# A change to a kernel

A Trainium2 kernel in raw Bass. Each change is traced through the code before it is run; then its result is given, and at the end why.

## The inputs

From the reference program:

~~~python
kernel_name = 'mk_decoder_preln_d1_seqx_r4_41ae4d'
~~~

The reference program's inputs, by name, type and shape:

~~~text
x: float32 [8, 512, 256]
ctx_1024: float32 [8, 64, 256]
mask_SxS2_ik1: int32 [512, 64]
L0_attn_w_q: float32 [16, 64, 256]
L0_attn_w_k: float32 [16, 64, 256]
L0_attn_w_v: float32 [16, 64, 256]
L0_attn_w_o: float32 [1024, 256]
L0_xattn_Wq: float32 [256, 256]
L0_xattn_bq: float32 [256]
L0_xattn_Wk: float32 [256, 256]
L0_xattn_bk: float32 [256]
L0_xattn_Wv: float32 [256, 256]
L0_xattn_bv: float32 [256]
L0_ffn_w1_w: float32 [1024, 256]
L0_ffn_w1_s: float32 [1024]
L0_ffn_w2_w: float32 [1024, 256]
L0_ffn_w2_s: float32 [1024]
L0_ffn_h1_w: float32 [1024, 1024]
L0_ffn_h1_s: float32 [1024]
L0_ffn_h2_w: float32 [1024, 1024]
L0_ffn_h2_s: float32 [1024]
L0_ffn_w3_w: float32 [256, 1024]
L0_ffn_w3_s: float32 [256]
~~~

## The kernel

This version passes the check below. Parts that the changes do not touch are left out, as marked.

~~~python
import concourse.bass as bass
from concourse import mybir
from contextlib import ExitStack
B, T, C, H = 8, 512, 256, 16
NT = 4
NEG = -1e30
EPS = 1e-5
NG, NP = B * H, B * H // 2
FIRST_BYTE = 16512
class Waits:
    def __init__(self, e):
        self.e, self.at = e, {}
    def wait_ge(self, sem, n):
        if n > self.at.get(sem.name, 0):
            self.at[sem.name] = n
            self.e.wait_ge(sem, n)
# ... lines 17 to 180 left out
        if kind in ("ls", "lc", "rs", "ln0", "ln2", "tt2", "rows", "rows_high", "rows_low"):
# ... lines 182 to 187 left out
BY_BLOCK = 2
def later():
    ln = ("lsum", "lpow", "lnorm")
    def xs(b):
# ... lines 192 to 200 left out
    def also(b, at):
        n = b + 1
        out = []
        if n < B:
            first = 1 if b == 0 else 0
# ... lines 206 to 227 left out
    for b in range(B):
        if b == B - 1:
            o.append(("flag", 1))
        if b:
            for m in range(8):
                o += [(k, b, m) for k in ("g", "u", "silu", "hm")]
                if b == B - 1 and m == 2:
                    o += [("ft", 1), ("fm", 1)]
                if m:
                    o += [("hh", b, m - 1), ("hl", b, m - 1)]
                if b == B - 1 and m in (3, 5):
# ... lines 239 to 245 stand in the diff
            elif (b, m) == (0, 1):
                o += [("h", 0, 1)] + also(0, ("h", 1)) + [("gelu", 0, 1), ("hst", 0, 1), ("big", 16)]
            elif (b, m) == (0, 3):
                o += [("h", 0, 3), ("ft", 0), ("fm", 0), ("gelu", 0, 3), ("hst", 0, 3)] + also(0, ("h", 3))
            else:
                o += [(k, b, m) for k in ("h", "gelu", "hst")] + also(b, ("h", m))
            if b == 0 and m == 2:
                o.append(("flag", 0))
            if 0 < b < 6 and m < 2:
                o.append(("look", 2 * b - 2 + m))
# ... lines 256 to 278 stand in the diff
         for engine in BATCH}
for _engine in ORDER:
    ORDER[_engine] += later()
def counted(engine, *kinds):
    seq = [i for i in ORDER[engine] if i[0] in kinds]
    return {i[1:] if len(kinds) == 1 else i: n + 1 for n, i in enumerate(seq)}
def program(nc, A, out):
    RMAX = bass.bass_isa.ReduceOp.max
    f32, f32r, i32 = mybir.dt.float32, mybir.dt.float32r, mybir.dt.int32
    ACT, ALU, AX = mybir.ActivationFunctionType, mybir.AluOpType, mybir.AxisListType
    root = ExitStack()
    x1_d = nc.dram_tensor("x1_scratch", (B, T, C), f32, kind="Internal").ap()
# ... lines 291 to 296 stand in the diff
    x2_v = x2_d.rearrange("b (t p) c -> b p t c", p=128)
    out_v = out.rearrange("b (t p) c -> b p t c", p=128)
    def sem(name):
        return root.enter_context(nc.semaphore(name))
    def at(kb, name, shape, dt=f32):
        return nc.alloc_sbuf_tensor_at(name, shape, dt, offset=FIRST_BYTE + round(1024 * kb))
    psum = [root.enter_context(nc.psum_tensor(f"bank{i}", [128, 512], f32)) for i in range(8)]
    ident = at(0, "ident", [128, 128])
    half = at(0.5, "half", [128, NT])
    small = at(0.53125, "lnsmall", [128, NT, 9])
    stats = [at(0.6875 + 0.09375 * i, f"stats{i}", [128, 24]) for i in range(4)]
# ... lines 308 to 314 stand in the diff
    Wq = at(L, "Wq", [128, 2, 2, 1024], f32r)
    Wk = at(L + 16, "Wk", [128, 2, 2, 1024], f32r)
    Wv = at(L + 32, "Wv", [128, 2, 2, 1024], f32r)
    Vb = [at(L + k, f"V{i}", [128, NT, 4, 256], f32r) for i, k in enumerate((48, 148))]
    XTb = [at(L + 64 + 8 * i, f"XT{i}", [128, 2, 2, 512], f32r) for i in range(2)]
    xn = at(L + 80, "xn", [128, NT, 256])
# ... lines 321 to 330 left out
    w1 = at(L, "w1", [128, 2, 2, 1024], f32r)
    w2 = at(L + 16, "w2", [128, 2, 2, 1024], f32r)
# ... lines 333 to 337 left out
    mi = mneg[:, :].bitcast(i32)
    bvb = at(L + 46, "bvb", [128, 256])
    bqf = at(L + 47, "bqf", [128, 256])
    kT = at(L + 48, "kT", [128, 2, 2, 512], f32r)
# ... lines 342 to 348 stand in the diff
    qf = [at(L + 88 + 2 * i, f"qf{i}", [128, 512]) for i in range(2)]
    xs = [at(L + k, f"xs{i}", [128, NT, 256]) for i, k in enumerate((84, 118))]
    xns = at(L + 80, "xns0", [128, NT, 256])
# ... lines 352 to 354 left out
    pf = [at(L + 108 + 2 * i, f"pf{i}", [128, 4, 128]) for i in range(2)]
# ... lines 356 to 359 left out
    s3b = at(L + 117, "s3b", [128, 256])
    go = at(L + 122, "go", [128, 1024])
    hw = [at(L + k, f"hw{m}", [128, 2, 1024], f32r) for m, k in enumerate((148, 156, 128, 136, 164, 172, 180, 188))]
    Hb = [at(L + k, f"Hb{m}", [128, 2, 512], f32r) for m, k in enumerate((32, 36, 40, 48, 52, 56, 60, 144))]
# ... lines 364 to 369 stand in the diff
    s_x1st = [sem("s_x1st0"), sem("s_x1st1")]
    s_ald = [sem(f"s_ald{k}") for k in range(7)]
    s_x0 = sem("s_x0")
# ... lines 373 to 389 left out
    def part(w, i, c, a, b):
# ... lines 391 to 394 left out
    for name, W, scale, c, a, b, k in (
# ... lines 396 to 399 left out
        src = A[name].rearrange("p (k f) -> p k f", k=2)
        src = src[:, :, a:b] if c is None else src[:, c, a:b]
        t = stage[k].rearrange("p (k f) -> p k f", k=2) if c is None else stage[k][:, 0:b - a]
        apieces.append((src, part(W, 0, c, a, b), part(W, 1, c, a, b), scale, t, k))
    for c in range(2):
        cs = slice(c * 1024, c * 1024 + 1024)
        apieces.append((A["wo"][:, cs], flat(Wo, 0)[:, cs], flat(Wo, 1)[:, cs], 1.0, stage[5 + c], 5 + c))
    again = {7: 3, 8: 5, 9: 6}
# ... lines 408 to 419 stand in the diff
            use, turn = (turn % 8,), turn + 1
        else:
            continue
        banks[item] = [psum[k] for k in use]
        earlier[item] = [user[k] for k in use if user[k] is not None]
        for j, k in enumerate(use):
            user[k] = (item, j)
    bank = {item: b[0] for item, b in banks.items()}
    def read_done(item, j):
# ... lines 429 to 436 left out
        if kind in ("k", "q"):
# ... lines 438 to 454 left out
        if kind in ("xs", "xsr"):
# ... lines 456 to 465 left out
            return s_h, 8 * n + a[1] + 1
        if kind == "ft":
# ... lines 468 to 476 stand in the diff
        return banks[item]
    def keep_warm(e, out, n):
        for _ in range(n):
# ... lines 480 to 503 left out
    def pe_attention(e, w):
# ... lines 505 to 515 left out
        def rows(b, j):
# ... lines 517 to 522 left out
        def project(P, kind):
            b, fs = P // 8, slice(P % 8 * 128, P % 8 * 128 + 128)
            W, X = (Wk if kind == "k" else Wq), XTb[b % 2]
# ... lines 526 to 593 left out
        def copy(dst, src, scale=1.0):
            return e.activation(dst, src, ACT.Copy, scale=scale)
# ... lines 596 to 630 left out
        def minus(dst, a, b):
            return e.tensor_tensor(dst, a, b.bitcast(f32), ALU.subtract)
# ... lines 633 to 707 left out
            e.tensor_tensor_reduce(P_tile(P, i, a), banks["S", P, max(i, 1)][a][:, slice(*S_COLS[i])], cmask[:, 512 - n:512], -1.0, 3.0e38,
                                   ALU.add, ALU.min, stats[P % 4][:, k:k + 1]).then_inc(s_max, 1)
# ... lines 710 to 761 left out
    def sp_attention(e, w):
        def piece(j):
            src, hi, lo, scale, tile, k = apieces[j]
# ... lines 765 to 796 left out
    s_xtt, s_xtv, s_xts, s_xtd = sem("s_xtt"), sem("s_xtv"), sem("s_xts"), sem("s_xtd")
    s_xk, s_xkf, s_xkhi, s_xklo = sem("s_xk"), sem("s_xkf"), sem("s_xkhi"), sem("s_xklo")
    s_xf, s_xfhi, s_xflo = sem("s_xf"), sem("s_xfhi"), sem("s_xflo")
    s_bq, s_bqhi, s_bqlo, s_xc, s_xcf = sem("s_bq"), sem("s_bqhi"), sem("s_bqlo"), sem("s_xc"), sem("s_xcf")
    s_xv, s_xvf, s_xvhi, s_xvlo = sem("s_xv"), sem("s_xvf"), sem("s_xvhi"), sem("s_xvlo")
    s_xsc, s_xsT, s_xd = sem("s_xsc"), sem("s_xsT"), sem("s_xd")
    s_xS, s_xmask, s_xe, s_xr = sem("s_xS"), sem("s_xmask"), sem("s_xe"), sem("s_xr")
    s_xpT, s_xphi, s_xplo = sem("s_xpT"), sem("s_xphi"), sem("s_xplo")
    s_xo, s_xacc2, s_x2st = sem("s_xo"), sem("s_xacc2"), sem("s_x2st")
    s_gu, s_silu, s_h = sem("s_gu"), sem("s_silu"), sem("s_h")
    s_hhi, s_hlo = [sem("s_hhi0"), sem("s_hhi1")], sem("s_hlo")
# ... lines 808 to 818 stand in the diff
    halves = [rowtile[:, a:a + 512] for a in (0, 512)]
    wholes = {"A": (stA[:, :], 4), "B": (stB[:, :], 5), "F": (go[:, :], 6), "C": (stC[:, :], 7)}
    ct = A["ctxT"].rearrange("p k n -> p (k n)")
    for src, dst, cs, k in ((ct, ctr, 0, 0), (ct, ctr, 1, 1), (A["xwk"], XWk, 0, 0), (A["xwq"], XWq, 0, 1),
                            (A["xwv"], XWv, 0, 0)):
        c = slice(cs * 512, cs * 512 + 512)
        pieces.append((src[:, c], fl4(dst, 0)[:, c], fl4(dst, 1)[:, c], halves[k], k))
    for W, n, tiles in ((w1, "w1", "BA"), (w2, "w2", "BA")):
        for k in range(2):
            cs = slice(k * 1024, k * 1024 + 1024)
# ... lines 829 to 837 left out
    T_P0 = max(n for (P, _), n in T_at.items() if P == NP - 2)
    def split_done(js):
        for j in js:
            yield s_lo2, j + 1
# ... lines 842 to 857 stand in the diff
        return s_xtd, 64 * (b - BY_BLOCK + 1)
    def xt_rows(b, which, j):
        if b < BY_BLOCK:
            return bank["xt", b, which, j][:, :]
# ... lines 862 to 873 left out
        on = m in POOL_HI
        return s_hhi[0 if on else 1], (3 if on else 5) * b + len([i for i in range(m + 1) if (i in POOL_HI) == on])
    def pe_rest(e, w, steps):
        low = e.alloc_register("low_parts")
# ... lines 878 to 890 left out
        def hidden(out, src, m, ready, new=None, scores_of=0):
            for c in range(8):
                cs = slice(c * 128, c * 128 + 128)
                if c == 4 and scores_of:
                    scores_by_rows(scores_of)
                w.wait_ge(*ready(c))
                e.matmul(out[:, :], hw[m][:, 0, cs], src(0, c), start=c == 0, stop=False)
                if c < 7:
                    e.matmul(out[:, :], hw[m][:, 0, cs], src(1, c), start=False, stop=False)
            if new is not None:
                look_up(new)
            with e.If_ne(low, 0):
                for c in range(8):
                    e.matmul(out[:, :], hw[m][:, 1, c * 128:c * 128 + 128], src(0, c), start=False, stop=False)
            return e.matmul(out[:, :], hw[m][:, 0, 896:1024], src(1, 7), start=False, stop=True)
        for item in ORDER["PE"]:
# ... lines 907 to 1000 left out
            elif kind in ("g", "u"):
# ... lines 1002 to 1004 left out
                W, js = (w1, W1) if kind == "g" else (w2, W2)
# ... lines 1006 to 1019 left out
                e.matmul(out[:, :], W[:, 0, 1, ms], XTs[:, 1, 1, :], start=False, stop=True).then_inc(s_gu, 1)
            elif kind == "h":
                b, m = a
                out, = claim(w, item)
                if b == 0:
                    for s in split_done((9 + m,)):
# ... lines 1026 to 1058 stand in the diff
        for item in ORDER["ACT"]:
            kind, *a = item
            if kind in steps:
                steps[kind](*a)
            elif kind == "fh":
                src, hi, lo, tile, k = pieces[a[0]]
# ... lines 1065 to 1067 left out
                copy(hi, tile).then_inc(s_hi2, 1)
            elif kind == "big":
                src, hi, lo, tile, k = pieces[a[0]]
                w.wait_ge(s_lo2, a[0] + 1)
                e.activation(tile, lo.bitcast(f32), ACT.Abs, accum_out=rmax[0][:, a[0] - 5:a[0] - 4]).then_inc(s_big, 1)
            elif kind == "xkh":
                w.wait_ge(s_xkf, a[0] + 1)
                w.wait_ge(s_av, 2 * (NP - 4))
                copy(kT[:, 0, a[0], :], qf[a[0]][:, :]).then_inc(s_xkhi, 1)
            elif kind == "xvh":
                w.wait_ge(s_xvf, a[0] + 1)
                w.wait_ge(s_S, 3 * NP)
                copy(vT[:, a[0], 0, :], qf[a[0] % 2][:, 0:256]).then_inc(s_xvhi, 1)
            elif kind == "xth":
# ... lines 1082 to 1084 left out
                elif which:
                    w.wait_ge(s_xtv, b - BY_BLOCK + 1)
# ... lines 1087 to 1141 left out
            elif kind == "silu":
# ... lines 1143 to 1155 left out
                e.activation(gt[n % 3][:, :], bank["g", b, m][:, :], ACT.Silu,
                             scale=s1c[:, 0, m:m + 1]).then_inc(s_silu, 1)
            elif kind == "hh" and a[1] not in POOL_HI:
# ... lines 1159 to 1161 left out
                if b:
                    w.wait_ge(s_hid, 8 * b)
# ... lines 1164 to 1169 left out
                copy(Hb[m][:, 0, :], gt[n % 3][:, :]).then_inc(s_hhi[1], 1)
            elif kind == "gelu":
                b, m = a
                n = 8 * b + m
                w.wait_ge(s_hid, n + 1)
                w.wait_ge(s_hst[n % 2], 16 * (n // 2))
                if n < 2:
                    for s in staged_done((13,)):
                        w.wait_ge(*s)
                e.activation(go_[n % 2], bank["h", b, m][:, :], ACT.Gelu, scale=s1c[:, 2, m:m + 1]).then_inc(s_gelu, 1)
            elif kind == "w3":
                w.wait_ge(s_wl3[a[0]], 16)
# ... lines 1182 to 1207 stand in the diff
        for item in ORDER["DVE"]:
            kind, *a = item
            if kind in steps:
                steps[kind](*a)
            elif kind == "fl":
                src, hi, lo, tile, k = pieces[a[0]]
                w.wait_ge(s_hi2, a[0] + 1)
                minus(lo, tile, hi).then_inc(s_lo2, 1)
            elif kind == "mask":
# ... lines 1217 to 1219 left out
                e.tensor_scalar(mneg[:, :], m01[:, :], 1.0, 1e9, ALU.subtract, ALU.mult).then_inc(s_m01, 1)
            elif kind == "bqa":
                w.wait_ge(s_v, NP)
                w.wait_ge(s_cld[2], 16)
                for m in range(2):
                    e.tensor_scalar(bqf[:, m * 128:m * 128 + 128], ident[:, :], 0.0, bqk[:, 0, m:m + 1], ALU.mult,
                                    ALU.add).then_inc(s_bq, 1)
# ... lines 1227 to 1348 left out
            elif kind == "xpl":
                b = a[0]
                w.wait_ge(s_xphi, b + 1)
                if b == 0:
                    minus(pT[:, 1, :], bank["xpt", 0][:, :], pT[:, 0, :]).then_inc(s_xplo, 1)
                else:
                    me = own[b % 2]
                    minus(pT[own[1 - b % 2], 1, :], bank["xpt", b][me, :], pT[me, 0, :]).then_inc(s_xplo, 1)
            elif kind == "xoa":
                b, tt = a
                w.wait_ge(s_xs[0], 16 * (b + 1))
                w.wait_ge(s_xo, 2 * b + tt + 1)
# ... lines 1361 to 1366 left out
            elif kind == "hm":
# ... lines 1368 to 1370 left out
                w.wait_ge(s_gu, 2 * n + 2)
                w.wait_ge(s_silu, n + 1)
                w.wait_ge(s_cld[3], 16)
                e.scalar_tensor_tensor(g[:, :], bank["u", b, m][:, :], s1c[:, 1, m:m + 1], g[:, :], ALU.mult,
                                       ALU.mult).then_inc(s_h, 1)
            elif kind == "hl":
                b, m = a
                g = gt[(8 * b + m) % 3]
                w.wait_ge(*hhi_at(b, m))
                minus(Hb[m][:, 1, :], g[:, :], Hb[m][:, 0, :]).then_inc(s_hlo, 1)
            elif kind == "flag":
# ... lines 1382 to 1388 stand in the diff
                e.tensor_reduce(flags[:, 2 * i:2 * i + 1], r, AX.X, ALU.max).then_inc(s_found, 1)
            elif kind == "fm":
                w.wait_ge(s_ft, FLAGS.index(a[0]) + 1)
                e.tensor_reduce(flags[0:1, 2 * a[0] + 1:2 * a[0] + 2], bank["ft", a[0]][0:1, 0:128], AX.X, ALU.max).then_inc(s_flag, 1)
            elif kind == "look":
                k = a[0]
                bits = stA[:, :].bitcast(i32)
                w.wait_ge(s_look, 16 * (k + 1))
                e.tensor_scalar(bits, bits, 0xFFF, None, ALU.bitwise_and).then_inc(s_and, 1)
                w.wait_ge(s_and, k + 1)
                e.tensor_reduce(rmax[1][:, k:k + 1], bits, AX.X, ALU.max, apply_absolute_value=True).then_inc(s_rest, 1)
            elif kind == "w3":
# ... lines 1401 to 1432 stand in the diff
            if kind in steps:
                steps[kind](*a)
            elif kind == "pz":
                w.wait_ge(s_T, T_P0)
                for i in range(2):
                    e.memset(pf[i][:, :, :], 0.0).then_inc(s_pz, 1)
# ... lines 1439 to 1442 left out
            elif kind == "hh" and a[1] in POOL_HI:
# ... lines 1444 to 1446 left out
                if b:
                    w.wait_ge(s_hid, 8 * b)
                else:
                    w.wait_ge(s_xv, 4)
                    w.wait_ge(s_xf, 2)
                    w.wait_ge(s_xc, 1)
# ... lines 1453 to 1466 stand in the diff
            if kind == "xload":
                b = a[0]
# ... lines 1469 to 1476 left out
                e.dma_start(xs[i][:, :, :], x1_v[b]).then_inc(s_xs[i], 16)
# ... lines 1478 to 1481 left out
            elif kind == "ld":
                src, hi, lo, tile, k = pieces[a[0]]
# ... lines 1484 to 1487 left out
                e.dma_start(tile, src).then_inc(s_ld2[k], 16)
            elif kind == "mb":
                w.wait_ge(s_v, NP)
                e.dma_start(mi, A["mask"]).then_inc(s_cld[0], 16)
                e.dma_start(bvb[:, :], A["bv"].broadcast_to([128, 256])).then_inc(s_cld[1], 16)
# ... lines 1493 to 1500 left out
            elif kind == "td":
# ... lines 1502 to 1507 left out
                w.wait_ge(s_xtt, 4 * (b - BY_BLOCK + 1))
                e.dma_start(xt_d[b].rearrange("q p f -> p q f"), xtt[:, :, :]).then_inc(s_xts, 16)
                w.wait_ge(s_xts, 16 * (b - BY_BLOCK + 1))
# ... lines 1511 to 1513 left out
            elif kind == "xst":
                w.wait_ge(s_xacc2, 2 * a[0] + 2)
                e.dma_start(x2_v[a[0]], xs[0][:, :, :]).then_inc(s_x2st, 16)
            elif kind == "hst":
# ... lines 1518 to 1520 left out
                e.dma_start(h_d[b, m], go_[n % 2]).then_inc(s_hst[n % 2], 16)
            elif kind == "lookld":
# ... lines 1523 to 1527 left out
                e.dma_start(stA[:, :], looks[k]).then_inc(s_look, 16)
            elif kind == "w3":
                k = a[0]
                if k == 0:
                    w.wait_ge(s_rest, len(looks))
                else:
# ... lines 1534 to 1571 stand in the diff
            w.wait_ge(s_hst[i], 16 * 4 * B)
    with nc.Block() as block:
        @block.sync
        def _(e):
# ... lines 1576 to 1579 left out
        def _(e):
# ... lines 1581 to 1583 left out
        def _(e):
# ... lines 1585 to 1587 left out
        def _(e):
# ... lines 1589 to 1591 left out
        def _(e):
# ... lines 1593 to 1600 left out
    I = {k: np.asarray(v) for k, v in inputs.items()}
# ... lines 1602 to 1637 left out
~~~

## The check

Each version is built for the chip and then run in the instruction-level simulator with its race detector on. The run must end, and the outputs must be finite and agree with the reference within bounds. A version can fail by a data race, a semaphore race, a deadlock, NaN or inf, wrong values, a read of memory that it has not written, or a refusal by the build. The simulator fills memory that was never written with NaN and refuses most reads of bytes that still belong to an earlier tile.

## Change 1, to the kernel above

~~~diff
--- before.py
+++ after.py
@@ -239,7 +239,7 @@
                     o.append(("w3", m // 2 - 1))
             o += [("hh", b, 7), ("hl", b, 7)] + also(b, ("w", 7))
         if b == B - 1:
-            o += [("gfetch", 0, m) for m in range(4)] + [("wfetch", 0), ("wfetch", 1)]
+            o += [("src", 0, r) for r in ("11", "12", "22")] + [("wld", 0), ("wld", 1), ("src", 0, "21"), ("xg", 0), ("xg", 1)]
         for m in range(8):
             if (b, m) == (0, 0):
                 o += [("h", 0, 0)] + also(0, ("h", 0)) + [("gelu", 0, 0), ("hst", 0, 0), ("big", 15)]
@@ -256,23 +256,63 @@
             if (0 < b < 6 and m == 0) or (b < 5 and m == 2):
                 o.append(("lookld", look))
                 look += 1
+            if 1 <= b <= 4:
+                j = 2 * b - 2 + m // 4
+                o.append((("sumld", "sums", "sumst", "sumlook")[m % 4], j))
             if b == B - 1:
-                if m:
-                    o.append(("wsplit", m - 1))
-                    if m < 7:
-                        o.append(("wfetch", m + 1))
-                if 0 < m < 5:
-                    o += [("gsplit", 0, 2 * m - 2), ("gsplit", 0, 2 * m - 1)]
-                if m < 4:
-                    o.append(("gfetch", 0, m + 4))
-    o += [("wsplit", 7), ("use", 1)]
-    for b in range(B):
-        o.append(("xg", b))
-        o += [("gh", b, m) for m in range(8)]
-        if b + 1 < B:
-            for m in range(8):
-                o += [("gfetch", b + 1, m), ("gsplit", b + 1, m)]
-        o.append(("gout", b))
+                if m < 5:
+                    o.append(("wld", m + 2))
+                if 1 < m < 6:
+                    o += [(k, 0, 0, m - 2) for k in ("oh", "ol")]
+                if m == 6:
+                    o += [("tsum", 0, j, k) for j in range(3) for k in range(4)]
+    o.append(("use", 1))
+    for p in range(B // 2):
+        o += pair(p)
+    return o
+PRODUCTS = 7
+QUARTER = {1: 0, 4: 1, 5: 2, 6: 3}
+def pair(p):
+    o = []
+    last = p == B // 2 - 1
+    def after(i, m):
+        if i == 0:
+            return [("s1", p, m)]
+        if i == 1:
+            return [("c11", p, m)]
+        return [(("u2", "u3", "c21", "c22", "c12")[i - 2], p, m)]
+    def split(q, m):
+        return [("ge", p, q, m)] * (q > 0) + [("Gh", p, q, m), ("Gl", p, q, m)]
+    for i in range(PRODUCTS):
+        new = (p, i + 1) if i < PRODUCTS - 1 else (p + 1, 0)
+        for m in range(4):
+            o.append(("prod", p, i, m))
+            if new[0] < B // 2:
+                o += [("oh", *new, m), ("ol", *new, m)]
+            if m:
+                o += after(i, m - 1)
+            if m > 1 and i in QUARTER:
+                o += split(QUARTER[i], m - 2)
+        o += after(i, 3)
+        if i in QUARTER:
+            o += split(QUARTER[i], 2) + split(QUARTER[i], 3)
+        if i == 0:
+            if p:
+                o += [("go", p - 1, 3), ("of", 2 * p - 1), ("xg", 2 * p + 1)]
+            o += [("tsum", p, 3, k) for k in range(4)]
+        if i == 2:
+            o.append(("go", p, 0))
+        if 2 <= i <= 5 and not last:
+            o.append(("src", p + 1, ("11", "12", "22", "21")[i - 2]))
+        if i == 5:
+            if not last:
+                o += [("tsum", p + 1, j, k) for j in range(3) for k in range(4)]
+            o += [("go", p, 1), ("of", 2 * p)]
+            if not last:
+                o.append(("xg", 2 * p + 2))
+    o.append(("go", p, 2))
+    if last:
+        o += [("go", p, 3), ("of", 2 * p + 1)]
     return o
 LOOP = range(6)
 ORDER = {engine: steps(HEAD[engine]) + [i for c in LOOP for i in batch(engine, c)] + steps(TAIL[engine])
@@ -291,6 +331,7 @@
     x2_d = nc.dram_tensor("x2_scratch", (B, T, C), f32, kind="Internal").ap()
     xt_d = nc.dram_tensor("xt_scratch", (B, 4, 128, 256), f32, kind="Internal").ap()
     xa_d = nc.dram_tensor("xa_scratch", (B, 4, 128, 256), f32, kind="Internal").ap()
+    ws_d = nc.dram_tensor("ws_scratch", (7, 128, 2048), f32, kind="Internal").ap()
     h_d = nc.dram_tensor("h_scratch", (B, 8, 128, T), f32, kind="Internal").ap()
     x_in = A["x"].rearrange("b (t p) c -> b p t c", p=128)
     x1_v = x1_d.rearrange("b (t p) c -> b p t c", p=128)
@@ -308,7 +349,7 @@
     sm = at(1.0625, "sm0", [128, NT, 9])
     st = at(1.21875, "st0", [128, 12])
     flags = at(1.28125, "flags", [128, 8])
-    rmax = [at(1.375 + 0.0625 * i, f"rmax{i}", [128, 16]) for i in range(2)]
+    rmax = [at(1.3125, "rmax0", [128, 16]), at(1.375, "rmax1", [128, 32])]
     bqk = at(1.5, "bqk", [128, 2, 2])
     s1c = at(1.53125, "s1c", [128, 4, 8])
     L = 1.65625
@@ -342,7 +383,6 @@
     kq = at(L + 92, "kq", [128, 2, B, 2, 64], f32r)
     ctr = at(L + 56, "ctr", [128, 2, 2, 512], f32r)
     XTs = at(L + 64, "XTs0", [128, 2, 2, 512], f32r)
-    hx = [at(L + 64 + 2 * i, f"hx{i}", [128, 512]) for i in range(4)]
     stA = at(L + 76, "stageA", [128, 1024])
     bqr = at(L + 82, "bqr", [128, 2, 2, 128], f32r)
     stB = at(L + 72, "stageB", [128, 1024])
@@ -364,6 +404,15 @@
     gt = [at(L + k, f"gt{i}", [128, 512]) for i, k in enumerate((46, 126, 196))]
     kbias = at(L + 200, "kbias", [128, 512])
     stC = at(L + 202, "stageC", [128, 1024])
+    opb = [at(L + k, f"op{i}", [128, 4, 2, 512], f32r) for i, k in enumerate((0, 172))]
+    srcb = [at(L + k, f"src{i}", [128, 4, 512]) for i, k in enumerate((64, 16, 24, 72, 80))]
+    wset = [at(L + k, f"ws{i}", [128, 4, 4, 128], f32r) for i, k in enumerate((108, 198, 148, 156, 128, 136, 164))]
+    sA = at(L + 188, "sA", [128, 4, 512])
+    uB = at(L + 48, "uB", [128, 4, 512])
+    G = [at(L + k, f"G{i}", [128, 2, 512], f32r) for i, k in enumerate((32, 36, 40, 44, 56, 60, 144, 122))]
+    Gf = [at(L + k + 2, f"Gf{i}", [128, 512]) for i, k in enumerate((32, 36, 40, 44, 56, 60, 144, 122))]
+    xg = [at(L + k, f"xg{i}", [128, NT, 256]) for i, k in enumerate((118, 88))]
+    fout = [at(L + k, f"ft{i}", [128, 512]) for i, k in enumerate((126, 196))]
     s_const = sem("s_const")
     s_cld = [sem(f"s_cld{k}") for k in range(5)]
     s_xld = [sem(f"s_xld{k}") for k in range(3)]
@@ -408,12 +457,12 @@
     K_W, Q_W, V_W, O_W = (1, 5), (2, 7), (3, 8), 10
     STAGED = {(0, 0): 2, (0, 1): 3, (1, 0): 8, (1, 1): 5}
     banks, earlier = {}, {}
-    user, turn, turn_h = [None] * 8, 0, 0
+    user, turn = [None] * 8, 0
     for item in ORDER["PE"]:
-        if item[0] == "gh":
-            use, turn_h = (turn_h % 4,), turn_h + 1
-        elif item[0] == "gout":
-            use = (4, 5, 6, 7)
+        if item[0] == "prod":
+            use = (item[3],)
+        elif item[0] == "go" and item[2] in (0, 2):
+            use = (4, 5) if item[2] == 0 else (6, 7)
         elif item[0] in ("S", "T"):
             use, turn = (turn % 8, (turn + 1) % 8), turn + 2
         elif item[0] in ("rows", "k", "q", "v", "AV", "O", "xk", "xf", "xc", "xv", "xs", "xsr", "xpt", "xt", "xo", "ft", "g", "u", "h"):
@@ -468,9 +517,11 @@
             return s_flag, FLAGS.index(n) + 1
         if kind == "h":
             return s_gelu, 8 * n + a[1] + 1
-        if kind == "gh":
-            return s_gelu2, 8 * n + a[1] + 1
-        return s_fs, 2 * (4 * n + j) + 1
+        if kind == "prod":
+            if a[1] < 2:
+                return (s_s1, 4 * n + a[2] + 1) if a[1] == 0 else (s_ge, ge_at["c11", n, a[2]])
+            return s_add, add_at[("u2", "u3", "c21", "c22", "c12")[a[1] - 2], n, a[2]]
+        return s_fs, 4 * (2 * n + a[1] // 2) + 2 * j + 1
     def claim(w, item):
         for before, j in earlier[item]:
             w.wait_ge(*read_done(before, j))
@@ -808,11 +859,17 @@
     s_hid, s_gelu, s_hst = sem("s_hid"), sem("s_gelu"), [sem("s_hst0"), sem("s_hst1")]
     s_rest, s_found, s_ft, s_flag = sem("s_rest"), sem("s_found"), sem("s_ft"), sem("s_flag")
     s_look, s_and = sem("s_look"), sem("s_and")
-    s_hl, s_h2hi, s_h2lo = [sem(f"s_hl{k}") for k in range(8)], sem("s_h2hi"), sem("s_h2lo")
+    s_sld, s_sst, s_ssum, s_slook = sem("s_sld"), sem("s_sst"), sem("s_ssum"), sem("s_slook")
+    s_sand = sem("s_sand")
+    s_src, s_T2 = [sem(f"s_src{k}") for k in range(5)], sem("s_T2")
+    s_ws = [sem(f"s_ws{k}") for k in range(3)]
+    s_ohi, s_olo, s_pr = sem("s_ohi"), sem("s_olo"), sem("s_pr")
+    s_s1, s_add, s_ge = sem("s_s1"), sem("s_add"), sem("s_ge")
+    s_Ghi, s_Glo, s_go = sem("s_Ghi"), sem("s_Glo"), sem("s_go")
     s_wl3, s_w3hi, s_w3lo = [sem("s_wl3_0"), sem("s_wl3_1")], sem("s_w3hi"), sem("s_w3lo")
-    s_hid2, s_gelu2, s_ghi, s_glo = sem("s_hid2"), sem("s_gelu2"), sem("s_ghi"), sem("s_glo")
-    s_out, s_fs, s_xg = sem("s_out"), sem("s_fs"), sem("s_xg")
-    s_final = [sem(f"s_final{t}") for t in range(NT)]
+    s_out, s_fs = sem("s_out"), sem("s_fs")
+    s_xg = [sem(f"s_xg{k}") for k in range(2)]
+    s_final = [sem(f"s_final{t}") for t in range(4)]
     fl4 = lambda w, i: w[:, i].rearrange("p k f -> p (k f)")
     pieces = []
     rowtile = xns[:, :, :].rearrange("p t c -> p (t c)")
@@ -842,16 +899,37 @@
     def staged_done(js):
         for j in js:
             yield (s_big, j - 4) if j >= 5 else (s_lo2, j + 1)
-    Gb = [x[:, :, :, :].rearrange("p a k f -> p (a k f)").rearrange("p (c n) -> p c n", c=8) for x in (w1, w2)]
     w3f = [kq[:, :, :, :, :].rearrange("p a b k n -> p (a b k n)"), vT[:, :, :, :].rearrange("p a b n -> p (a b n)")]
     w3 = [x.rearrange("p (c n) -> p c n", c=8) for x in w3f]
-    hl = [t[:, :] for t in qf] + [t[:, :, :].rearrange("p t k -> p (t k)") for t in pf] + [t[:, :] for t in hx]
-    xnf = xns[:, :, :].rearrange("p t c -> p (t c)")
     xsf = xs[0][:, :, :].rearrange("p t c -> p (t c)")
-    ot = [xnf[:, 256 * t:256 * t + 256] for t in range(NT)]
     go_ = [go[:, 0:512], go[:, 512:1024]]
     stage3 = [stA[:, :], xsf]
     looks = [A["h2"][m] for m in range(8)] + [A["w3"][:, 0:1024], A["w3"][:, 1024:2048]]
+    SET = (0, 1, 2, 4, 6, 5, 3)
+    add_at, ge_at = counted("DVE", "u2", "u3", "c21", "c22", "c12"), counted("ACT", "c11", "ge")
+    def roles(p):
+        r = {"11": 0, "12": 1, "22": 2, "21": 3, "T3": 4}
+        for _ in range(p):
+            r = {"11": r["11"], "12": r["T3"], "22": r["21"], "21": r["12"], "T3": r["22"]}
+        return r
+    def loads(p, role):
+        at = roles(p)[role]
+        n = sum(roles(q)[x] == at for q in range(p + 1) for x in ("11", "12", "22", "21"))
+        return s_src[at], 16 * n
+    def operand(p, i):
+        r = roles(p)
+        return srcb[r[("11", "21", "11", "T3", "21", "12", "22")[i]]]
+    def made(p, i, k):
+        if i in (0, 1, 6):
+            return loads(p, ("11", "21")[i] if i < 2 else "22")
+        return s_T2, 16 * p + 4 * {2: 2, 3: 0, 4: 3, 5: 1}[i] + k + 1
+    def product_at(p, i, m):
+        return 28 * p + 4 * i + m + 1
+    def slot(p, q, m):
+        return 4 * (q % 2) + m
+    def slot_free(p, q):
+        n = (4 * p + q - 2) // 2 + 1
+        return (s_go, n) if q % 2 == 0 else (s_out, 2 * n)
     def ln_at(b, which):
         return 4 * LN.index((b, which))
     def moved(b):
@@ -1026,33 +1104,53 @@
                         w.wait_ge(*s)
                 hidden(out, lambda i, c: Hb[c][:, i, :], m, lambda c: (s_hlo, 8 * b + c + 1),
                        {(0, 0): 3, (0, 4): 0}.get((b, m)), b + 1 if m == (2 if b == 0 else 1) and b + 1 < B else 0).then_inc(s_hid, 1)
-            elif kind == "gh":
-                b, m = a
+            elif kind == "prod":
+                p, i, m = a
                 out, = claim(w, item)
-                w.wait_ge(s_w3lo, 2 + m + 1)
-                hidden(out, lambda i, c: Gb[i][:, c, :], m, lambda c: (s_h2lo, 8 * b + c + 1)).then_inc(s_hid2, 1)
-            elif kind == "gout":
-                b = a[0]
+                x, W = opb[(7 * p + i) % 2], wset[i]
+                fresh = i not in (1, 3, 6)
+                w.wait_ge(s_ws[i % 3], 16 * (i // 3 + 1))
+                w.wait_ge(s_olo, 4 * (7 * p + i) + 4)
+                with e.If_ne(low, 0):
+                    for k in range(4):
+                        for part in range(2):
+                            n = e.matmul(out[:, :], W[:, m, k, :].bitcast(f32), x[:, k, part, :].bitcast(f32),
+                                         start=fresh and k == part == 0, stop=k == 3 and part == 1, skip_group_check=True)
+                    n.then_inc(s_pr, 1)
+                with e.Else():
+                    for k in range(4):
+                        for part in range(2):
+                            n = e.matmul(out[:, :], W[:, m, k, :], x[:, k, part, :], start=fresh and k == part == 0,
+                                         stop=k == 3 and part == 1, skip_group_check=True)
+                    n.then_inc(s_pr, 1)
+            elif kind == "go":
+                p, q = a
+                if q in (0, 2):
+                    claim(w, item)
+                out = psum[4:6] if q < 2 else psum[6:8]
                 w.wait_ge(s_w3lo, 2)
-                out = claim(w, item)
                 rows = [slice(t * 128, t * 128 + 128) for t in range(NT)]
-                for tiles in ((0, 1), (2, 3)) if b < B - 1 else ((0, 1), (2,), (3,)):
-                    for c in range(8):
-                        w.wait_ge(s_ghi, 8 * b + c + 1)
-                        for t in tiles:
-                            e.matmul(out[t][:, 0:256], Hb[c][:, 0, rows[t]], w3[0][:, c, :], start=c == 0, stop=False)
-                        if c == 7:
-                            with e.If_ne(low, 0):
-                                for k in range(8):
-                                    for t in tiles:
-                                        e.matmul(out[t][:, 0:256], Hb[k][:, 0, rows[t]], w3[1][:, k, :], start=False,
-                                                 stop=False)
-                        w.wait_ge(s_glo, 8 * b + c + 1)
-                        for t in tiles:
-                            i = e.matmul(out[t][:, 0:256], Hb[c][:, 1, rows[t]], w3[0][:, c, :], start=False,
-                                         stop=c == 7)
-                            if c == 7:
-                                i.then_inc(s_out, 1)
+                k0, first = 4 * (q in (1, 2)), q in (0, 2)
+                for j in range(2):
+                    at = [out[j][:, 256 * t:256 * t + 256] for t in range(2)]
+                    for c in range(4):
+                        g = G[slot(p, q, c)]
+                        for part in range(2):
+                            w.wait_ge((s_Ghi, s_Glo)[part], 4 * (4 * p + q) + c + 1)
+                            for t in range(2):
+                                n = e.matmul(at[t], g[:, part, rows[2 * j + t]], w3[0][:, k0 + c, :],
+                                             start=first and c == part == t == 0, stop=c == 3 and part == 1,
+                                             skip_group_check=True)
+                            if c == 3 and part == 0:
+                                with e.If_ne(low, 0):
+                                    for k in range(4):
+                                        for t in range(2):
+                                            e.matmul(at[t], G[slot(p, q, k)][:, 0, rows[2 * j + t]], w3[1][:, k0 + k, :],
+                                                     start=False, stop=False, skip_group_check=True)
+                    if not first:
+                        n.then_inc(s_out, 1)
+                    elif j == 1:
+                        n.then_inc(s_go, 1)
     def act_rest(e, w, steps):
         def copy(dst, src):
             return e.activation(dst, src, ACT.Copy)
@@ -1182,26 +1280,40 @@
                 w.wait_ge(s_xS, B)
                 w.wait_ge(s_xo, 2 * B)
                 copy(w3f[0][:, a[0] * 1024:a[0] * 1024 + 1024], stage3[a[0]]).then_inc(s_w3hi, 1)
-            elif kind == "wsplit":
-                m = a[0]
-                w.wait_ge(s_wl3[m % 2], 16 * (m // 2 + 2))
-                w.wait_ge(s_hid, 8 * (B - 1) + m + 1)
-                copy(hw[m][:, 0, :], stage3[m % 2]).then_inc(s_w3hi, 1)
-            elif kind == "gh":
-                b, m = a
-                n = 8 * b + m
-                w.wait_ge(s_hid2, n + 1)
-                w.wait_ge(s_glo, n - 1)
-                if n < 2:
-                    w.wait_ge(s_hlo, 8 * B)
-                e.activation(gt[n % 2][:, :], bank[item][:, :], ACT.Gelu,
-                             scale=s1c[:, 3, m:m + 1]).then_inc(s_gelu2, 1)
-                w.wait_ge(s_gelu2, n + 1)
-                if b:
-                    w.wait_ge(s_out, 4 * b)
-                else:
+            elif kind == "oh":
+                p, i, k = a
+                g = 7 * p + i
+                w.wait_ge(*made(p, i, k))
+                if g == 0:
+                    w.wait_ge(s_gu, 16 * B)
+                elif g == 1:
                     w.wait_ge(s_hid, 8 * B)
-                copy(Hb[m][:, 0, :], gt[n % 2][:, :]).then_inc(s_ghi, 1)
+                else:
+                    w.wait_ge(s_pr, 4 * (g - 1))
+                copy(opb[g % 2][:, k, 0, :], operand(p, i)[:, k, :]).then_inc(s_ohi, 1)
+            elif kind == "s1":
+                p, m = a
+                w.wait_ge(s_pr, product_at(p, 0, m))
+                if p:
+                    w.wait_ge(s_add, add_at["c22", p - 1, m])
+                copy(sA[:, m, :], psum[m][:, :]).then_inc(s_s1, 1)
+            elif kind == "c11":
+                p, m = a
+                w.wait_ge(s_pr, product_at(p, 1, m))
+                w.wait_ge(*slot_free(p, 0))
+                e.activation(Gf[slot(p, 0, m)][:, :], psum[m][:, :], ACT.Gelu,
+                             scale=s1c[:, 3, m:m + 1]).then_inc(s_ge, 1)
+            elif kind == "ge":
+                p, q, m = a
+                x = Gf[slot(p, q, m)][:, :]
+                w.wait_ge(s_add, add_at[(None, "c21", "c22", "c12")[q], p, m])
+                f = m + 4 * (q < 3)
+                e.activation(x, x, ACT.Gelu, scale=s1c[:, 3, f:f + 1]).then_inc(s_ge, 1)
+            elif kind == "Gh":
+                p, q, m = a
+                w.wait_ge(s_ge, ge_at[("ge", p, q, m) if q else ("c11", p, m)])
+                w.wait_ge(*slot_free(p, q))
+                copy(G[slot(p, q, m)][:, 0, :], Gf[slot(p, q, m)][:, :]).then_inc(s_Ghi, 1)
     def dve_rest(e, w, steps):
         def minus(dst, x, y):
             return e.tensor_tensor(dst, x, y.bitcast(f32), ALU.subtract)
@@ -1382,7 +1494,8 @@
                 i = a[0]
                 if i == 1:
                     w.wait_ge(s_rest, len(looks))
-                    r = rmax[1][:, 0:len(looks)]
+                    w.wait_ge(s_slook, 8)
+                    r = rmax[1][:, 0:len(looks) + 8]
                 else:
                     w.wait_ge(s_big, LOOKED[i])
                     r = rmax[0][:, 0:LOOKED[i]]
@@ -1401,32 +1514,58 @@
                 cs = slice(a[0] * 1024, a[0] * 1024 + 1024)
                 w.wait_ge(s_w3hi, a[0] + 1)
                 minus(w3f[1][:, cs], stage3[a[0]], w3f[0][:, cs]).then_inc(s_w3lo, 1)
-            elif kind == "wsplit":
-                m = a[0]
-                w.wait_ge(s_w3hi, m + 3)
-                minus(hw[m][:, 1, :], stage3[m % 2], hw[m][:, 0, :]).then_inc(s_w3lo, 1)
-            elif kind == "gsplit":
-                b, m = a
-                w.wait_ge(s_h2hi, 8 * b + m + 1)
-                minus(Gb[1][:, m, :], hl[m], Gb[0][:, m, :]).then_inc(s_h2lo, 1)
-            elif kind == "gh":
-                b, m = a
-                n = 8 * b + m
-                w.wait_ge(s_ghi, n + 1)
-                minus(Hb[m][:, 1, :], gt[n % 2][:, :], Hb[m][:, 0, :]).then_inc(s_glo, 1)
-            elif kind == "gout":
+            elif kind == "sumlook":
+                j = a[0]
+                bits = stC[:, :].bitcast(i32)
+                w.wait_ge(s_sst, 48 * j + 48)
+                e.tensor_scalar(bits, bits, 0xFFF, None, ALU.bitwise_and).then_inc(s_sand, 1)
+                w.wait_ge(s_sand, j + 1)
+                e.tensor_reduce(rmax[1][:, len(looks) + j:len(looks) + j + 1], bits, AX.X, ALU.max,
+                                apply_absolute_value=True).then_inc(s_slook, 1)
+            elif kind == "ol":
+                p, i, k = a
+                g = 7 * p + i
+                w.wait_ge(s_ohi, 4 * g + k + 1)
+                minus(opb[g % 2][:, k, 1, :], operand(p, i)[:, k, :], opb[g % 2][:, k, 0, :]).then_inc(s_olo, 1)
+            elif kind == "u2":
+                p, m = a
+                w.wait_ge(s_pr, product_at(p, 2, m))
+                w.wait_ge(s_s1, 4 * p + m + 1)
+                if p:
+                    w.wait_ge(s_add, add_at["c12", p - 1, m])
+                e.tensor_tensor(uB[:, m, :], psum[m][:, :], sA[:, m, :], ALU.add).then_inc(s_add, 1)
+            elif kind == "u3":
+                p, m = a
+                w.wait_ge(s_pr, product_at(p, 3, m))
+                w.wait_ge(s_add, add_at["u2", p, m])
+                e.tensor_tensor(sA[:, m, :], psum[m][:, :], sA[:, m, :], ALU.add).then_inc(s_add, 1)
+            elif kind in ("c21", "c22", "c12"):
+                p, m = a
+                i, q, x = {"c21": (4, 1, sA), "c22": (5, 2, sA), "c12": (6, 3, uB)}[kind]
+                w.wait_ge(s_pr, product_at(p, i, m))
+                w.wait_ge(s_add, add_at["u3", p, m])
+                w.wait_ge(*slot_free(p, q))
+                e.tensor_tensor(Gf[slot(p, q, m)][:, :], psum[m][:, :], x[:, m, :],
+                                ALU.add).then_inc(s_add, 1)
+            elif kind == "Gl":
+                p, q, m = a
+                w.wait_ge(s_Ghi, 16 * p + 4 * q + m + 1)
+                minus(G[slot(p, q, m)][:, 1, :], Gf[slot(p, q, m)][:, :], G[slot(p, q, m)][:, 0, :]).then_inc(s_Glo, 1)
+            elif kind == "of":
                 b = a[0]
-                for t in range(NT):
-                    n, o = 4 * b + t, ot[t]
+                s3 = s3b[:, :].rearrange("p (o n) -> p o n", o=1).broadcast_to([128, 2, 256])
+                for j in range(2):
+                    n = 2 * b + j
+                    o = fout[j][:, :].rearrange("p (t n) -> p t n", t=2)
+                    x = xg[b % 2][:, 2 * j:2 * j + 2, :]
                     w.wait_ge(s_out, n + 1)
                     w.wait_ge(s_cld[4], 16)
-                    w.wait_ge(s_final[t], 16 * b)
-                    if b == 0:
-                        w.wait_ge(s_xtv, B - BY_BLOCK)
-                    e.tensor_tensor(o, banks[item][t][:, 0:256], s3b[:, :], ALU.mult).then_inc(s_fs, 1)
+                    w.wait_ge(s_fs, 2 * n - 2)
+                    e.tensor_tensor(o, psum[4 + 2 * (b % 2) + j][:, :].rearrange("p (t n) -> p t n", t=2), s3,
+                                    ALU.mult).then_inc(s_fs, 1)
                     w.wait_ge(s_fs, 2 * n + 1)
-                    w.wait_ge(s_xg, 16 * (b + 1))
-                    e.tensor_tensor(o, o, xs[1][:, t, :], ALU.add).then_inc(s_fs, 1)
+                    w.wait_ge(s_xg[b % 2], 16 * (b // 2 + 1))
+                    e.tensor_tensor(x, x, o, ALU.add).then_inc(s_fs, 1)
     def pool_rest(e, w, steps):
         for item in ORDER["POOL"]:
             kind, *a = item
@@ -1453,14 +1592,36 @@
                     if m == 7:
                         w.wait_ge(s_av, 2 * NP)
                 e.tensor_scalar(Hb[m][:, 0, :], gt[n % 3][:, :], 1.0, 1.0, ALU.mult, ALU.mult).then_inc(s_hhi[0], 1)
-            elif kind == "gsplit":
-                b, m = a
-                w.wait_ge(s_hl[m], 16 * (b + 1))
-                if b:
-                    w.wait_ge(s_hid2, 8 * b)
-                else:
-                    w.wait_ge(s_gu, 16 * B)
-                e.tensor_scalar(Gb[0][:, m, :], hl[m], 1.0, 1.0, ALU.mult, ALU.mult).then_inc(s_h2hi, 1)
+            elif kind == "sums":
+                j = a[0]
+                x = [stC[:, 256 * q:256 * q + 256] for q in range(4)]
+                w.wait_ge(s_sst, 48 * j + 32)
+                e.tensor_tensor(x[3], x[2], x[3], ALU.add).then_inc(s_ssum, 1)
+                e.tensor_tensor(x[2], x[0], x[2], ALU.subtract).then_inc(s_ssum, 1)
+                w.wait_ge(s_ssum, 4 * j + 2)
+                e.tensor_tensor(x[0], x[3], x[0], ALU.subtract).then_inc(s_ssum, 1)
+                w.wait_ge(s_ssum, 4 * j + 3)
+                e.tensor_tensor(x[1], x[1], x[0], ALU.subtract).then_inc(s_ssum, 1)
+            elif kind == "tsum":
+                p, j, k = a
+                r = roles(p)
+                out, x, y = ((("T3", "22", "12"), ("12", "12", "11"), ("11", "22", "12"), ("21", "21", "11")))[j]
+                out, x, y = (srcb[r[n]][:, k, :] for n in (out, x, y))
+                if j == 0:
+                    w.wait_ge(*loads(p, "22"))
+                    w.wait_ge(*loads(p, "12"))
+                    if p:
+                        w.wait_ge(s_olo, 28 * p)
+                    else:
+                        w.wait_ge(s_w3lo, 2)
+                        w.wait_ge(s_xtv, B - BY_BLOCK)
+                else:
+                    if j == 1:
+                        w.wait_ge(*loads(p, "11"))
+                    else:
+                        w.wait_ge(s_olo, 28 * p + 4 * (j - 2) + k + 1)
+                    w.wait_ge(s_T2, 16 * p + 4 * (j - 1) + k + 1)
+                e.tensor_tensor(out, x, y, ALU.subtract).then_inc(s_T2, 1)
     def sp_rest(e, w):
         for item in ORDER["SP"]:
             kind, *a = item
@@ -1534,38 +1695,77 @@
                     w.wait_ge(s_ln2, ln_at(B - 1, 1) + 4)
                     w.wait_ge(s_x2st, 16 * B)
                 e.dma_start(stage3[k], A["w3"][:, k * 1024:k * 1024 + 1024]).then_inc(s_wl3[k], 16)
-            elif kind == "wfetch":
-                m = a[0]
-                w.wait_ge(s_w3lo, m + 1)
-                e.dma_start(stage3[m % 2], A["h2"][m]).then_inc(s_wl3[m % 2], 16)
-            elif kind == "gfetch":
-                b, m = a
-                n = 8 * b + m
-                if n < 4:
-                    w.wait_ge(s_xvlo, 4)
-                    w.wait_ge(s_xpT, B)
-                    w.wait_ge(*moved(B - 1))
-                elif b == 0:
+            elif kind == "sumld":
+                j = a[0]
+                m, cs = j // 2, slice(256 * (j % 2), 256 * (j % 2) + 256)
+                if j == 0:
+                    for s in staged_done((15,)):
+                        w.wait_ge(*s)
+                w.wait_ge(s_slook, j)
+                for i in range(2):
+                    e.dma_start(stC[:, 512 * i:512 * i + 512].rearrange("p (h f) -> p h f", h=2),
+                                A["h2"][m + 4 * i].rearrange("p (h f) -> p h f", h=2)[:, :, cs]).then_inc(s_sld, 16)
+            elif kind == "sums":
+                j = a[0]
+                m = j // 2
+                cs = slice(512 * m + 256 * (j % 2), 512 * m + 256 * (j % 2) + 256)
+                w.wait_ge(s_sld, 32 * (j + 1))
+                e.dma_start(ws_d[0:2, :, cs].rearrange("s p f -> p s f"),
+                            stC[:, 0:512].rearrange("p (s f) -> p s f", s=2)).then_inc(s_sst, 16)
+                e.dma_start(ws_d[6, :, cs], stC[:, 768:1024]).then_inc(s_sst, 16)
+            elif kind == "sumst":
+                j = a[0]
+                m = j // 2
+                cs = slice(512 * m + 256 * (j % 2), 512 * m + 256 * (j % 2) + 256)
+                w.wait_ge(s_ssum, 4 * j + 4)
+                e.dma_start(ws_d[2:6, :, cs].rearrange("s p f -> p s f"),
+                            stC[:, :].rearrange("p (s f) -> p s f", s=4)).then_inc(s_sst, 16)
+            elif kind == "wld":
+                i = a[0]
+                w.wait_ge(s_sst, 48 * 8)
+                if i < 2:
+                    w.wait_ge(s_xo, 2 * B)
+                    w.wait_ge(s_slook, 8)
+                else:
+                    w.wait_ge(s_hid, 8 * (B - 1) + i - 1)
+                    if i > 2:
+                        w.wait_ge(s_ws[i % 3], 16 * (i // 3))
+                e.dma_start(wset[i][:, :, :, :].bitcast(f32).rearrange("p m k n -> p (m k n)"), ws_d[SET[i]]).then_inc(s_ws[i % 3], 16)
+            elif kind == "src":
+                p, r = a
+                if p == 0:
                     w.wait_ge(s_gu, 16 * B)
-                else:
-                    w.wait_ge(s_h2lo, n - 7)
-                w.wait_ge(s_hst[n % 2], 16 * (n // 2 + 1))
-                e.dma_start(hl[m], h_d[b, m]).then_inc(s_hl[m], 16)
+                    if r == "21":
+                        w.wait_ge(s_w3lo, 2)
+                        w.wait_ge(s_xo, 2 * B)
+                else:
+                    i = {"11": 2, "12": 3, "22": 4, "21": 5}[r]
+                    w.wait_ge(s_olo, 28 * (p - 1) + 4 * i + 4)
+                    w.wait_ge(s_T2, 16 * p)
+                b, m0 = 2 * p + (r[1] == "2"), 4 * (r[0] == "2")
+                w.wait_ge(s_hst[0], 64 * (b + 1))
+                w.wait_ge(s_hst[1], 64 * (b + 1))
+                sem_, _ = loads(p, r)
+                e.dma_start(srcb[roles(p)[r]][:, :, :], h_d[b, m0:m0 + 4].rearrange("k p t -> p k t")).then_inc(sem_, 16)
             elif kind == "xg":
                 b = a[0]
-                if b:
-                    w.wait_ge(s_fs, 8 * b)
-                else:
+                if b == 0:
                     w.wait_ge(s_ln2, ln_at(B - 1, 0) + 4)
+                elif b == 1:
+                    w.wait_ge(s_xts, 16 * (B - BY_BLOCK))
+                    w.wait_ge(s_xklo, 2)
+                else:
+                    for j in range(2):
+                        w.wait_ge(s_final[2 * (b % 2) + j], 16 * (b // 2))
                 w.wait_ge(s_x2st, 16 * (b + 1))
-                e.dma_start(xs[1][:, :, :], x2_v[b]).then_inc(s_xg, 16)
-            elif kind == "gout":
+                e.dma_start(xg[b % 2][:, :, :], x2_v[b]).then_inc(s_xg[b % 2], 16)
+            elif kind == "of":
                 b = a[0]
-                for t in range(NT):
-                    w.wait_ge(s_fs, 2 * (4 * b + t) + 2)
-                    e.dma_start(out_v[b][:, t, :], ot[t]).then_inc(s_final[t], 16)
-        for t in range(NT):
-            w.wait_ge(s_final[t], 16 * B)
+                for j in range(2):
+                    w.wait_ge(s_fs, 2 * (2 * b + j) + 2)
+                    e.dma_start(out_v[b][:, 2 * j:2 * j + 2, :], xg[b % 2][:, 2 * j:2 * j + 2, :]).then_inc(s_final[2 * (b % 2) + j], 16)
+        for t in range(4):
+            w.wait_ge(s_final[t], 16 * (B // 2))
         w.wait_ge(s_x2st, 16 * B)
         for i in range(2):
             w.wait_ge(s_x1st[i], 16 * (B // 2))
~~~

### Trace

1. Hunks in order.
 - `later()`: `gfetch/gsplit/wsplit/gh/gout` leave. `src, wld, sumld/sums/sumst/sumlook, tsum, oh/ol` and `pair(p)` enter (seven products per batch pair, Winograd form).
 - `ws_d`: new DRAM scratch. `rmax0` moves to 1.3125 and `rmax1` grows to 32 columns. `hx` goes.
 - New SBUF aliases: `opb, srcb, wset, sA, uB, G, Gf, xg, fout`.
 - Banks: `prod` takes bank m, `go` takes 4,5 or 6,7. New `read_done` entries and new semaphores.
 - Helpers: `roles, loads, operand, made, slot, slot_free`.
 - PE `prod`/`go`; ACT `oh, s1, c11, ge, Gh`; DVE `sumlook, ol, u2, u3, c21, c22, c12, Gl, of`; POOL `sums, tsum`; SP `sumld … of`.

2. Small columns. `flags` is 32 B from 1.28125 and ends at 1.3125. `rmax0` is 64 B and ends at 1.375. `rmax1` is 128 B and ends at 1.5, where `bqk` starts. Flag 1 reads 10 + 8 = 18 columns of 32. Nothing overlaps.

3. Weight sums. `stC` holds W11, W12, W21, W22 as x0..x3. POOL gives x3 = S1, x2 = W11−W21 = S3, x0 = S1−W11 = S2, x1 = W12−S2 = S4. Does POOL overwrite before the raw parts are saved? It waits `s_sst, 48*j + 32`: at j = 0 that is 32, both raw stores; at j = 7 it is 368. `sumst` brings the count to 48j+48, `sumlook` waits for that, and the next `sumld` waits `s_slook, j`. The chain closes for j = 0, 3 and 7.

4. Algebra. `SET=(0,1,2,4,6,5,3)` gives W11, W12, S2, S3, W22, S1, S4 against B11, B21, T2, T3, B21−T2 (= −T4), T1, B22. Bank m: product 0 starts, `s1` saves P1, and product 1 adds, giving C11. Product 2 starts; `u2` is P1+P6. Product 3 adds; `u3` is U3. Product 4 gives C21 with the sign folded in; product 5 gives C22; product 6 adds onto product 5 and, with `uB`, gives C12. Each is the Winograd result.

5. Counts. `product_at(0,6,3)` = 28, and the first product of p = 1 gives 29. Does `oh` overwrite an operand in use? Buffer g%2 waits `s_pr, 4*(g-1)`: g = 2 waits 4, product 0 complete; g = 27 waits 104, product 25 complete. `s_ws[i % 3]` takes sets 0, 3, 6 with waits 16, 32, 48, and each later load first waits for the earlier value. No semaphore race there.

6. Source rotation. At p = 1 the slots are 11:0, 12:4, 22:3, 21:1, T3:2. Is slot 0 reloaded while T4 still reads T2? `src` waits `s_olo` for product 2 and `s_T2, 16 * p`, which covers every difference of the previous pair. Slot 4 was T3, covered by i = 3. T3 of p = 1 writes the old "22" only after `s_olo, 28 * p`. This holds.

7. `go` and `of`. `start` falls only on c = part = t = 0, so t = 1 finds clear bits in that bank and overwrites, as the Trainium skill's PSUM page describes for groups on disjoint columns. `s_out` reaches 4p+1, 4p+2 after q = 1 and 4p+3, 4p+4 after q = 3; `of` waits 2b+j+1. The `go` claim value 4(2p+q//2)+2j+1 equals `of`'s 2n+1. `fout[j]` reuse waits 2n−2, the add of n−2. The final waits are 64 per semaphore, four batches each. All consistent.

8. Slot reuse. `slot_free(0,0)` and `slot_free(0,1)` are 0; (0,2) waits `s_go` 1; (0,3) waits `s_out` 2; (1,1) waits `s_out` 4. These cover reuse of G by G. No cycle: `go(p,0)` precedes `c22`, `go(p,1)` precedes `c12`, and `go(p-1,3)` precedes `c21` of p.

9. First use of each alias against its old owner, p = 0. `opb0` (w1) waits `s_gu, 16*B`; `opb1` (172–188, hw5 and hw6) waits `s_hid, 64`. `wset[2..6]` (hw0..hw4) wait `s_hid` 57..61. `sA` (hw7) and `uB` (Hb3, Hb4) are written behind `s_pr`, and PE runs its products after h(7,7). G0..G6 cover Hb space and gt0, also behind PE's last reads. Owners of some bytes, such as L+44..46, stand in left-out lines.

10. G7 stands at L+122, 4 KiB, to L+126. `go = at(L + 122, "go", [128, 1024])` is exactly those bytes. `go_[0]` is 122–124 and `go_[1]` is 124–126. Their readers are the stores `e.dma_start(h_d[b, m], go_[n % 2]).then_inc(s_hst[n % 2], 16)`. Batch 7's last two, (7,6) and (7,7), read `go_[0]` and `go_[1]` and bring each semaphore to 512.

11. Who writes G7 first? `slot(0,1,3)` = 7. `c21` of (0,3) writes `Gf[7]` = 124–126 on DVE, `ge` rewrites it on ACT, and `Gh` writes `G[7][:,0,:]` = 122–124 on ACT. Is the (7,7) store complete by then? `c21` waits `s_pr` 20, `s_add` for u3, and `slot_free(0,1)` = 0. None counts `s_hst`.

12. Is there an indirect order? ACT's last `s_hst` wait is in gelu(7,7): 16*(63//2) = 496, store (7,5); gelu(7,6) also waits 496, store (7,4). SP's `src` for pair 0 waits `64*(b+1)` with b = 0 or 1, so 64 or 128, and is issued before h(7,0). Pair 1's `src` waits 192 or 256. The first wait for 512 is `src` of pair 3 with b = 7. PE's products 0..4 of pair 0 need `s_ws`, `s_olo` and readers' counts; set 6, the last load, is issued after h(7,4), ahead of stores (7,6) and (7,7). So no semaphore behind `s_pr` 20 contains either completion.

13. Could SP queue order help? The DMA page of the Trainium skill says only the full completion increment shows a DMA finished. No DVE or ACT instruction waits on anything SP issued after those stores. The old code never wrote `go` after the stores; it wrote `Hb`. The write of `Gf[7]` stays unordered against the store's read of `go_[1]`, and `Gh` likewise for `go_[0]`.

14. Remaining place: `xg` 1 at 88–92 (qf0, qf1) waits `s_xklo` but not `s_xvlo`. SP has already passed `s_xo, 2 * B` in `wld` 0; whether PE's `xo` waits on `s_xvlo` is in left-out lines, so this is not counted.

15. Weighing. Algebra, counts and bank use trace through. The missing order is at G7 over `go`: an unguarded write after a DMA read, on every schedule without a happens-before path. In elapsed time the stores probably finish long before product 4, so values would likely be right. A race detector that goes by ordering is expected to report it.

Verdict before the run: it fails with a data race (chance of passing: 10 in 100).

### Result

The version failed with a data race.

~~~text
RaceCondition: Single-core race (core 0)
WRITE(Gf7_174) without proper synchronization with prior op READ(go_121) that updates s_hst1 to 512, but this WRITE only waited on s_hst1 >= 496. The prior op is SDMA packets on HWDGE queue of SP (qSPDynamicHW) engines 0,1,2,3,4,5,6,7,8,9,10,11,12,13,14,15 (#260 on engine 0).
Prior Instruction I-648 :  SP DMACopy wait:S[s_gelu]>=64 out=[dt.float32@h_scratch_set+4128768:[[512, 128], [1, 512]]] in=[dt.float32@go_121_set+512:[[1024, 128], [1, 512]]] queue=qSPDynamicHW mode=Copy oob_is_err=True cce_op=AluOpType.bypass single_packet=False ant_dge_precooked=True  update:S[s_hst1]+=16
Current Instruction I-9782 : DVE TensorTensor wait:S[s_add]>=8 out=[dt.float32@Gf7_174_set:[[512, 128], [1, 512]]] in=[dt.float32@bank3_set:[[512, 128], [1, 512]], dt.float32@sA_157_set+1536:[[2048, 128], [1, 512]]] op=AluOpType.add  update:S[s_add]++1
~~~

## Trying a fix

Steps 10 to 13 found this fault. `Gf7` is `slot(0, 1, 3)`, written by DVE I-9782 over `go_[1]`, which SP store I-648 of (7,7) reads; DVE inherits only `s_hst1` 496. A repair can reach 512 on both stores before `c21`, which also orders ACT's later `Gh`.

~~~diff
--- before.py
+++ after.py
@@ -1543,4 +1543,7 @@
                 p, m = a
                 i, q, x = {"c21": (4, 1, sA), "c22": (5, 2, sA), "c12": (6, 3, uB)}[kind]
+                if p == 0 and slot(p, q, m) == 7:
+                    for stored in s_hst:
+                        w.wait_ge(stored, 64 * B)
                 w.wait_ge(s_pr, product_at(p, i, m))
                 w.wait_ge(s_add, add_at["u3", p, m])
~~~

Each `s_hst` semaphore ends at 512, so the waits cover every store out of `go`, and `s_add` carries that order to ACT before `ge` and `Gh` touch G7. SP issues the stores before any pair item, so no cycle appears. The remaining counts for `go`, `of` and the source slots trace through. The risk is a later fault that the stop at `c21` hid, or rounding in the sums; a pass is likelier than not. Chance of passing: 80 in 100.

The patched version passed the check.

The run shows that with both waits the race is gone and that the remaining pair code passes the check; neither wait was tried alone, and it was not run on a chip. This cures the fault. It holds DVE at the first `c21` into slot 7 until the last two stores are complete. The condition also matches `c12` of pair 0, m = 3, where `Waits` drops the repeated counts. No other place to mend shows in the printed lines.

## Why change 1 failed

The rule is that an engine's write over a buffer must be ordered, by a wait or a chain of waits, after the completion of each SP store that still reads it; a count one store short says nothing of the last. The message shows it, and the Trainium skill's DMA page agrees that only the full increment shows completion.

Before the change no printed line wrote `go` after gelu(7,7), and gelu's own wait protected each reuse.

The trace in hindsight. The forecast was right, and by the reported pair: steps 10 to 12 decided it.

Step 13 is false in "No DVE or ACT instruction waits on anything SP issued after those stores". ACT's `oh` for pair 1 waits on `s_src` loads, and DVE's `of` for batch 2 waits on `s_xg`; SP issues those loads after the stores. They come after `c21` of (0,3), so the finding stands.

Steps 9 and 14 left owners or waits to left-out lines. Step 14's doubt about `xg` was not counted as a fault; the patched version leaves that line unchanged and passed, which settles it for the checker. The remark in step 15 that the stores finish long before is a guess, not run.

To carry over. When new tiles are laid over an old buffer, list the DMAs that read that buffer last, and look for a wait, direct or through a chain of semaphores, that counts each of them in full ahead of an engine's first new write; a wait one store short orders nothing for the last one.
